# Two-way interleaved Sinkhorn steps on the Vector engine, and a projection phase that runs its matmuls and result copies one chunk late

A Trainium2 kernel in raw Bass, reviewed for correctness before it was run.

## The reference

~~~python
import numpy as np
import jax
import jax.numpy as jnp
def _softmax(x, axis=-1):
    return jax.nn.softmax(x, axis=axis)
def _gelu(x):
    return jax.nn.gelu(x, approximate=True)
def _silu(x):
    return jax.nn.silu(x)
def _sigmoid(x):
    return jax.nn.sigmoid(x)
def _layernorm(x, axis=-1, eps=1e-05):
    m = jnp.mean(x, axis=axis, keepdims=True)
    v = jnp.var(x, axis=axis, keepdims=True)
    return (x - m) / jnp.sqrt(v + eps)
def _scatter_add(tgt, idx, src, axis=0):
    return tgt.at[idx].add(src)
def _segment_sum(src, seg, n):
    return jax.ops.segment_sum(src, seg, n)
kernel_name = 'mk_macaron_d1_jaxref_r2_dce682'
def setup_inputs(seed: int=0):
    np.random.seed(seed)
    _w = jnp.asarray
    def _L0_attn_setup():
        import jax, jax.numpy as jnp
        import numpy as np
        import math
        D_MODEL = 1024
        D_STATE = 16
        EXPAND = 2
        D_INNER = D_MODEL * EXPAND
        DT_RANK = math.ceil(D_MODEL / 16)
        BATCH, SEQ_LEN = (2, 256)
        key = jax.random.key(seed)
        ks = jax.random.split(key, 6)
        x = jax.random.normal(ks[0], (BATCH, SEQ_LEN, D_INNER), dtype=jnp.float32)
        A_log = jnp.log(jax.random.uniform(ks[1], (D_INNER, D_STATE), minval=0.5, maxval=16.0, dtype=jnp.float32))
        D = jnp.ones((D_INNER,), dtype=jnp.float32)
        x_proj_w = 0.02 * jax.random.normal(ks[2], (DT_RANK + 2 * D_STATE, D_INNER), dtype=jnp.float32)
        dt_init_std = DT_RANK ** (-0.5)
        dt_proj_w = jax.random.uniform(ks[3], (D_INNER, DT_RANK), minval=-dt_init_std, maxval=dt_init_std, dtype=jnp.float32)
        dt = jnp.exp(jax.random.uniform(ks[4], (D_INNER,), dtype=jnp.float32) * (math.log(0.1) - math.log(0.001)) + math.log(0.001))
        dt = jnp.clip(dt, 0.0001, None)
        dt_proj_b = dt + jnp.log(-jnp.expm1(-dt))
        return {'x': x, 'A_log': A_log, 'D': D, 'x_proj_w': x_proj_w, 'dt_proj_w': dt_proj_w, 'dt_proj_b': dt_proj_b}
    _L0_attn_in = _L0_attn_setup()
    def _L0_ffn_setup():
        import jax, jax.numpy as jnp
        import numpy as np
        N_STREAMS = 4
        DIM = 512
        SINKHORN_ITERS = 50
        SINKHORN_TAU = 0.1
        RMS_EPS = 1.1920929e-07
        def sinkhorn_log(logits, num_iters=SINKHORN_ITERS, tau=SINKHORN_TAU):
            Z = logits / tau
            u0 = jnp.zeros(Z.shape[:-1], Z.dtype)
            v0 = jnp.zeros_like(u0)
            def step(carry, _):
                u, v = carry
                u = -jax.nn.logsumexp(Z + v[..., None, :], axis=-1)
                v = -jax.nn.logsumexp(Z + u[..., :, None], axis=-2)
                return ((u, v), None)
            (u, v), _ = jax.lax.scan(step, (u0, v0), None, length=num_iters)
            return jnp.exp(Z + u[..., :, None] + v[..., None, :])
        key = jax.random.key(seed)
        ks = jax.random.split(key, 6)
        B, T = (4, 1024)
        n, C = (N_STREAMS, DIM)
        wd = n * C
        x = jax.random.normal(ks[0], (B, T, wd), dtype=jnp.float32)
        W_res = 0.01 * jax.random.normal(ks[1], (n * n, wd), dtype=jnp.float32)
        W_pre = 0.01 * jax.random.normal(ks[2], (n, wd), dtype=jnp.float32)
        W_post = 0.01 * jax.random.normal(ks[3], (n, wd), dtype=jnp.float32)
        H_res_base = jnp.full((n, n), -0.5, dtype=jnp.float32)
        H_res_base = H_res_base.at[jnp.arange(n), jnp.arange(n)].set(0.0)
        H_pre_base = jnp.zeros((n,), dtype=jnp.float32).at[0].set(1.0)
        H_post_base = jnp.zeros((n,), dtype=jnp.float32)
        gate = jnp.array([5.0], dtype=jnp.float32)
        W_branch = 1.0 / np.sqrt(C) * jax.random.normal(ks[4], (C, C), dtype=jnp.float32)
        return {'x': x, 'W_res': W_res, 'W_pre': W_pre, 'W_post': W_post, 'H_res_base': H_res_base, 'H_pre_base': H_pre_base, 'H_post_base': H_post_base, 'gate': gate, 'W_branch': W_branch}
    _L0_ffn_in = _L0_ffn_setup()
    _d = {'L0_attn_x': _L0_attn_in['x'], 'L0_attn_A_log': _L0_attn_in['A_log'], 'L0_attn_D': _L0_attn_in['D'], 'L0_attn_x_proj_w': _L0_attn_in['x_proj_w'], 'L0_attn_dt_proj_w': _L0_attn_in['dt_proj_w'], 'L0_attn_dt_proj_b': _L0_attn_in['dt_proj_b'], 'L0_ffn_W_res': _L0_ffn_in['W_res'], 'L0_ffn_W_pre': _L0_ffn_in['W_pre'], 'L0_ffn_W_post': _L0_ffn_in['W_post'], 'L0_ffn_H_res_base': _L0_ffn_in['H_res_base'], 'L0_ffn_H_pre_base': _L0_ffn_in['H_pre_base'], 'L0_ffn_H_post_base': _L0_ffn_in['H_post_base'], 'L0_ffn_gate': _L0_ffn_in['gate'], 'L0_ffn_W_branch': _L0_ffn_in['W_branch']}
    _x0 = _d['L0_attn_x']
    _d['L0_attn_x'] = jax.random.normal(jax.random.fold_in(jax.random.key(seed), 1), (2, 2048, 2048), dtype=_x0.dtype)
    del _x0
    return _d
def reference(L0_attn_x, L0_attn_A_log, L0_attn_D, L0_attn_x_proj_w, L0_attn_dt_proj_w, L0_attn_dt_proj_b, L0_ffn_W_res, L0_ffn_W_pre, L0_ffn_W_post, L0_ffn_H_res_base, L0_ffn_H_pre_base, L0_ffn_H_post_base, L0_ffn_gate, L0_ffn_W_branch):
    def _L0_attn_ref(x, A_log, D, x_proj_w, dt_proj_w, dt_proj_b):
        import jax, jax.numpy as jnp
        import numpy as np
        import math
        D_MODEL = 1024
        D_STATE = 16
        EXPAND = 2
        D_INNER = D_MODEL * EXPAND
        DT_RANK = math.ceil(D_MODEL / 16)
        BATCH, SEQ_LEN = (2, 256)
        A = -jnp.exp(A_log)
        xp = jnp.einsum('bld,rd->blr', x, x_proj_w)
        dt_in = xp[..., :DT_RANK]
        B = xp[..., DT_RANK:DT_RANK + D_STATE]
        C = xp[..., DT_RANK + D_STATE:]
        dt = jax.nn.softplus(jnp.einsum('blr,dr->bld', dt_in, dt_proj_w) + dt_proj_b)
        dA = jnp.exp(dt[..., None] * A)
        dBx = dt[..., None] * B[:, :, None, :] * x[..., None]
        def step(h, inp):
            dA_t, dBx_t, C_t = inp
            h = dA_t * h + dBx_t
            y = jnp.einsum('bdn,bn->bd', h, C_t)
            return (h, y)
        h0 = jnp.zeros((x.shape[0], D_INNER, D_STATE), dtype=x.dtype)
        _, ys = jax.lax.scan(step, h0, (jnp.moveaxis(dA, 1, 0), jnp.moveaxis(dBx, 1, 0), jnp.moveaxis(C, 1, 0)))
        y = jnp.moveaxis(ys, 0, 1) + D * x
        return y
    def _L0_ffn_ref(x, W_res, W_pre, W_post, H_res_base, H_pre_base, H_post_base, gate, W_branch):
        import jax, jax.numpy as jnp
        import numpy as np
        N_STREAMS = 4
        DIM = 512
        SINKHORN_ITERS = 50
        SINKHORN_TAU = 0.1
        RMS_EPS = 1.1920929e-07
        def sinkhorn_log(logits, num_iters=SINKHORN_ITERS, tau=SINKHORN_TAU):
            Z = logits / tau
            u0 = jnp.zeros(Z.shape[:-1], Z.dtype)
            v0 = jnp.zeros_like(u0)
            def step(carry, _):
                u, v = carry
                u = -jax.nn.logsumexp(Z + v[..., None, :], axis=-1)
                v = -jax.nn.logsumexp(Z + u[..., :, None], axis=-2)
                return ((u, v), None)
            (u, v), _ = jax.lax.scan(step, (u0, v0), None, length=num_iters)
            return jnp.exp(Z + u[..., :, None] + v[..., None, :])
        B, T, nC = x.shape
        n = N_STREAMS
        C = nC // n
        x_norm = x * jax.lax.rsqrt(jnp.mean(x * x, axis=-1, keepdims=True) + RMS_EPS)
        H_res_logits = (x_norm @ W_res.T).reshape(B, T, n, n) + H_res_base
        H_pre_logits = x_norm @ W_pre.T + H_pre_base
        H_post_logits = x_norm @ W_post.T + H_post_base
        H_res = sinkhorn_log(H_res_logits)
        H_pre = jax.nn.softmax(H_pre_logits, axis=-1)
        H_post = jax.nn.softmax(H_post_logits, axis=-1)
        g = jax.nn.sigmoid(gate)[0]
        I = jnp.eye(n, dtype=H_res.dtype)
        H_res = (1.0 - g) * I + g * H_res
        x_streams = x.reshape(B, T, n, C)
        x_pre = jnp.einsum('btnc,btn->btc', x_streams, H_pre)
        y = x_pre @ W_branch
        x_mixed = jnp.einsum('btij,btjc->btic', H_res, x_streams)
        y_distributed = jnp.einsum('btc,btn->btnc', y, H_post)
        return (x_mixed + y_distributed).reshape(B, T, nC)
    x = L0_attn_x
    x = x + 0.5 * _L0_ffn_ref(_layernorm(x, axis=-1), L0_ffn_W_res, L0_ffn_W_pre, L0_ffn_W_post, L0_ffn_H_res_base, L0_ffn_H_pre_base, L0_ffn_H_post_base, L0_ffn_gate, L0_ffn_W_branch)
    x = x + _L0_attn_ref(_layernorm(x, axis=-1), L0_attn_A_log, L0_attn_D, L0_attn_x_proj_w, L0_attn_dt_proj_w, L0_attn_dt_proj_b)
    x = x + 0.5 * _L0_ffn_ref(_layernorm(x, axis=-1), L0_ffn_W_res, L0_ffn_W_pre, L0_ffn_W_post, L0_ffn_H_res_base, L0_ffn_H_pre_base, L0_ffn_H_post_base, L0_ffn_gate, L0_ffn_W_branch)
    return x
_drawn_inputs = setup_inputs
def setup_inputs(seed=0):
    import zlib
    import numpy as np
    out = dict(_drawn_inputs(seed))
    spreads = {'L0_attn_D': (1.0, 0.2), 'L0_ffn_H_post_base': (0.0, 0.8)}
    factors = {}
    for name, (base, spread) in spreads.items():
        noise = np.random.default_rng([zlib.crc32(name.encode()), seed]).standard_normal(out[name].shape)
        drawn = base * np.exp(spread * noise) if base else spread * noise
        out[name] = jnp.asarray(drawn.astype(out[name].dtype))
    for name, factor in factors.items():
        out[name] = (out[name] * factor).astype(out[name].dtype)
    return out
~~~

## The kernel before

This version passed the check below.

Parts that the change does not touch are left out, as marked.

~~~python
from contextlib import ExitStack
import concourse.bass as bass
from concourse import mybir
F32 = mybir.dt.float32
ALU = mybir.AluOpType
ACT = mybir.ActivationFunctionType
AX = mybir.AxisListType
P = 128
BATCH, SEQ, D = 2, 2048, 2048
TOKENS = BATCH * SEQ
STREAMS = 4
W = D // STREAMS
KB = W // P
DT = D // P
TPR = P // STREAMS
Q = 4
GT = Q * TPR
G = 8
R = G * Q
BLOCKS = TOKENS // (G * GT)
GH = 2 * G
HALVES = TOKENS // (GH * GT)
RING = 4
S = 16
RANK = 64
NP = RANK + 2 * S
NL = 24
T = 512
CHUNKS = TOKENS // T
CPB = SEQ // T
LN_EPS = 1e-5
RMS_EPS = 1.1920929e-07
TAU_INV = 10.0
ITERS_PER_ABSORB = 7
ABSORBS = 7
ASKS = 6 + 2 * ABSORBS
STEPS = 22 + (6 * ITERS_PER_ABSORB - 1) * ABSORBS
EXP_AND_LN = "natural_log_exp_and_others"
ONE, TWO = 1, 2
C_IDENT = 0
C_HALF = C_IDENT + P
C_SEL = C_HALF + 8
C_STREAM = C_SEL + Q * P
C_TOKEN = C_STREAM + STREAMS
C_COLS = C_TOKEN + TPR
class Memory:
    def __init__(self, nc, ctx, tag):
        self.nc, self.ctx, self.tag = nc, ctx, tag
    def sb(self, name, shape):
        return self.ctx.enter_context(self.nc.sbuf_tensor(f"{self.tag}_{name}", shape, F32))
    def ps(self, name, shape):
        return self.ctx.enter_context(self.nc.psum_tensor(f"{self.tag}_{name}", shape, F32))
def signals(nc, ctx, tag, names, pairs=("stored",)):
    s = {n: ctx.enter_context(nc.semaphore(f"{tag}_{n}")) for n in names}
    for n in pairs:
        s[n] = [ctx.enter_context(nc.semaphore(f"{tag}_{n}{h}")) for h in range(2)]
    return s
class Chain:
    def __init__(self, eng, sem, base):
        self.eng, self.sem, self.base, self.steps = eng, sem, base, 0
    def done(self, ins):
        ins.then_inc(self.sem, 1)
        self.steps += 1
    def wait(self):
        self.eng.wait_ge(self.sem, self.base + self.steps)
    def then(self, ins):
        self.done(ins)
        self.wait()
def bcast(ap, shape):
    return ap.broadcast_to(shape)
def row_statistics(nc, e, m, s, rows, b, rms):
    V = nc.vector
    with e.Fori(0, G // 2, 1) as gg:
        for h in range(2):
            e.wait_ge(s["loaded"][h], 16 + (b * (G // 2) + gg + 1) * 16)
            for q in range(Q):
                r = (gg * 2 + h) * Q + q
                V.bn_stats(m.bn[:, bass.ds(r, 1), :], rows[:, bass.ds((b % 2) * R + r, 1), :]).then_inc(s["bn"], 1)
    e.wait_ge(s["bn"], b * R + R)
    c = Chain(e, s["stat"], b * (28 if rms else 20))
    c.done(V.tensor_tensor(m.mvc[:, 0, :], m.bn[:, :, 1], m.bn[:, :, 4], ALU.add))
    c.done(V.tensor_tensor(m.dev[:, :], m.bn[:, :, 1], m.bn[:, :, 4], ALU.subtract))
    c.then(V.tensor_tensor(m.dev2[:, :], m.bn[:, :, 2], m.bn[:, :, 5], ALU.add))
    c.then(V.tensor_tensor(m.dev[:, :], m.dev[:, :], m.dev[:, :], ALU.mult))
    c.then(V.scalar_tensor_tensor(m.mvc[:, 1, :], m.dev[:, :], W / 4, m.dev2[:, :], ALU.mult, ALU.add))
    c.done(V.transpose(m.mT[:, 0, :], m.mvc[:, 0, :]))
    c.then(V.transpose(m.mT[:, 1, :], m.mvc[:, 1, :]))
    mT = m.mT[:, 0, :].rearrange("p (t j) -> p t j", j=STREAMS)
    vT = m.mT[:, 1, :].rearrange("p (t j) -> p t j", j=STREAMS)
    dT = m.dT[:, :].rearrange("p (t j) -> p t j", j=STREAMS)
# ... lines 91 to 97 left out
    c.then(V.tensor_reduce(m.var8[:, :], dT, AX.X, ALU.add))
    V.tensor_scalar(m.ve[:, :], m.var8[:, :], 1.0 / D, LN_EPS, ALU.mult, ALU.add).then_inc(s["ve"], 1)
    e.wait_ge(s["pow"], (b * 2 if rms else b) + 1)
    if rms:
        c.then(V.tensor_scalar(m.var8[:, :], m.var8[:, :], 1.0 / D, None, ALU.mult))
        c.then(V.tensor_tensor(m.t8[:, :], m.var8[:, :], m.pow1[:, :], ALU.mult))
        c.then(V.tensor_tensor(m.t8[:, :], m.t8[:, :], m.pow1[:, :], ALU.mult))
        V.tensor_scalar(m.msq[:, :], m.t8[:, :], RMS_EPS, None, ALU.add).then_inc(s["ve"], 1)
        e.wait_ge(s["pow"], b * 2 + 2)
        c.done(V.tensor_tensor(rstd, m.pow1[:, :], m.pow2[:, :], ALU.mult))
# ... lines 108 to 124 left out
def load_groups(sp, s, rows, src):
# ... lines 126 to 134 left out
    with sp.Fori(G, BLOCKS * G // 2, 1) as i:
        for h in range(2):
            sp.wait_ge(s["tp_full"], (i * 2 + h - 2 * G + 1) * KB)
            load(i * 2 + h, h)
def rows_of(x, n):
# ... lines 140 to 153 left out
def pool_roots(nc, e, m, s, b, rms):
    e.wait_ge(s["ve"], (b * 2 if rms else b) + 1)
    nc.gpsimd.tensor_tensor(m.pow1[:, :], m.ve[:, :], m.minus_half, ALU.pow).then_inc(s["pow"], 1)
    if rms:
        e.wait_ge(s["ve"], b * 2 + 2)
        nc.gpsimd.tensor_tensor(m.pow2[:, :], m.msq[:, :], m.minus_half, ALU.pow).then_inc(s["pow"], 1)
def ffn_program(nc, tag, s, src, dst, consts, w_logit, base, gate, w_branch):
    with ExitStack() as ctx:
        m = Memory(nc, ctx, tag)
        V, A, PE, POOL = nc.vector, nc.scalar, nc.tensor, nc.gpsimd
# ... lines 164 to 203 left out
        def _(sp):
            sp.dma_start(const[:, :], consts).then_inc(s["const"], 16)
            sp.dma_start(wl[:, :, :], w_logit).then_inc(s["weights"], 16)
            sp.dma_start(wb[:, :, :], w_branch).then_inc(s["weights"], 16)
            sp.dma_start(base_b[:, :], base.partition_broadcast(P)).then_inc(s["weights"], 16)
            sp.dma_start(gate_b[:, :], gate.partition_broadcast(P)).then_inc(s["weights"], 16)
            load_groups(sp, s, xh, src)
            def load_again(n, h):
# ... lines 212 to 214 left out
            for h in range(2):
                sp.sem_inc(s["again"][h], 16)
            sp.wait_ge(s["logits"], TWO + HALVES * GH)
            for n in range(RING):
                load_again(n, n % 2)
            with sp.Fori(RING // 2, GH // 2, 1) as i:
                for h in range(2):
                    sp.wait_ge(s["stored"][h], (i - RING // 2) * 16 + 32)
                    load_again(i * 2 + h, h)
        def slot_rows(n):
            return (ring, (n % RING) * Q) if n < GH else (xh, (n - GH) * Q)
        @block.gpsimd
        def _(pool):
            pool.wait_ge(s["const"], 16)
            with pool.Fori(0, BLOCKS, 1) as b:
                pool_roots(nc, pool, m, s, b, True)
            def build_pre(n, h, half):
                pool.wait_ge(s["coef"], half + 1)
                pool.wait_ge(s["xp_full"], n + 1)
                POOL.tensor_tensor(
                    pre_blk[:, h, :, :], bcast(token_mask.unsqueeze(1), [P, Q, TPR]),
                    bcast(m5[:, :, bass.ds(n, 1), 4], [P, Q, TPR]), ALU.mult).then_inc(s["pre_blk"], 1)
            def build_mix(n, h):
                pool.wait_ge(s["blk_free"], n + 1)
# ... lines 239 to 243 left out
                POOL.tensor_tensor(
                    post_blk[:, h, :, :], bcast(ident.unsqueeze(2), [P, P, 4]),
                    bcast(h_post[:, bass.ds(n, 1), :], [P, P, 4]), ALU.mult).then_inc(s["post_blk"], 1)
            build_pre(0, 0, 0)
            for half in range(HALVES):
# ... lines 249 to 259 left out
        def _(pe):
            pe.wait_ge(s["const"], 16)
            pe.wait_ge(s["weights"], 64)
            pe.sem_inc(s["logits"], TWO)
            pe.sem_inc(s["xp_full"], TWO)
            pe.sem_inc(s["y_full"], ONE)
            def logits(half):
                for g in range(GH + 1):
                    n = half * GH + g
                    if g < GH:
                        pe.wait_ge(s["norm"], n * Q + Q)
                        for k in range(KB):
                            pe.wait_ge(s["xT_in"], n * KB + k + 1)
                            for q in range(Q):
                                mm = PE.transpose(tp[k][:, q * P:(q + 1) * P],
                                                  xh[:, g * Q + q, k * P:(k + 1) * P], ident)
                            mm.then_inc(s["tp_full"], 1)
                    if g >= 1:
                        pe.wait_ge(s["xT_in"], KB + n * KB)
                        pe.wait_ge(s["lg_in"], n)
                        for d in range(DT):
                            mm = PE.matmul(lp[:, :], xT[:, (g - 1) % 2, d, :], wl[:, d, :],
                                           start=(d == 0), stop=(d == DT - 1))
                        mm.then_inc(s["logits"], 1)
            def coefficients_to_rows(half):
                pe.wait_ge(s["h5"], half + 1)
                for q in range(Q):
                    pe.wait_ge(s["rp_free"], half * Q + q + 1)
                    PE.matmul(rp[:, :], sel[:, q, :], h5[:, :, :, :].rearrange("p g i j -> p (g i j)"),
                              start=True, stop=True).then_inc(s["rp_full"], 1)
            def mix(half):
                def pre_mix(n):
# ... lines 292 to 296 left out
                    for k in range(KB):
                        for q in range(Q):
                            mm = PE.matmul(xp[:, k * GT + q * TPR:k * GT + (q + 1) * TPR],
                                           rows[:, r + q, k * P:(k + 1) * P], pre_blk[:, n % 2, q, :],
                                           start=True, stop=True)
                    mm.then_inc(s["xp_full"], 1)
                def branch(n):
                    pe.wait_ge(s["xpT_in"], ONE + n + 1)
                    pe.wait_ge(s["y_in"], n + 1)
                    for k in range(KB):
                        mm = PE.matmul(yp[:, :], xpT[:, k * GT:(k + 1) * GT], wb[:, k, :],
                                       start=(k == 0), stop=(k == KB - 1))
                    mm.then_inc(s["y_full"], 1)
                def mix_rows(n, q):
                    rows, r = slot_rows(n)
# ... lines 312 to 318 left out
                    PE.matmul(op[q % 2][:, :], post_blk[:, n % 2, q * TPR:(q + 1) * TPR, :]
                              .rearrange("p t i -> p (t i)"), y_sb[:, n % 2, :],
                              start=False, stop=True).then_inc(s["o_full"], 1)
                begin, end = half * GH, (half + 1) * GH
                pre_mix(begin)
# ... lines 324 to 339 left out
        def _(act):
            act.preload_act_table_set(EXP_AND_LN)
            act.wait_ge(s["weights"], 64)
            A.activation(ge[:, :], gate_b[:, :], ACT.Exp, scale=-1.0).then_inc(s["gate"], 1)
            act.sem_inc(s["xT_in"], KB)
# ... lines 345 to 351 left out
            def transposed(n, h):
                act.wait_ge(s["logits"], n + 1)
                for k in range(KB):
                    act.wait_ge(s["tp_full"], n * KB + k + 1)
                    A.activation(xT[:, h, k::KB, :],
                                 tp[k][:, :].rearrange("p (n j) -> p j n", j=STREAMS),
                                 ACT.Copy).then_inc(s["xT_in"], 1)
            def logits_in(n):
                act.wait_ge(s["logits"], TWO + n + 1)
                A.activation(lg[:, bass.ds(n, 1), :], lp[:, :].unsqueeze(1), ACT.Copy).then_inc(s["lg_in"], 1)
            def normalise_group(n):
                act.wait_ge(s["row"], n // G + 1)
                for q in range(Q):
                    normalise(nc, m, xh[:, bass.ds((n % GH) * Q + q, 1), :], n * Q + q).then_inc(s["norm"], 1)
            def pair(n, first=False, begin=False, end=False):
                if begin:
                    normalise_group(n)
# ... lines 369 to 383 left out
            def softmax_functions(half):
                for i, (out, in_, f) in enumerate(
                        [(hp[:, :, :], hp[:, :, :], ACT.Exp)]
                        + [(tmp[:, :, :], z[:, :, :], ACT.Exp), (sm[:, :, :], sm[:, :, :], ACT.Ln)] * 2
                        + [(pr[:, :, :], z[:, :, :], ACT.Exp)]):
                    act.wait_ge(s["ask"], half * ASKS + i + 1)
                    A.activation(out, in_, f).then_inc(s["given"], 1)
            def absorb_functions(half, a):
                act.wait_ge(s["ask"], half * ASKS + 6 + a * 2 + 1)
                A.activation(luv[:, :, :, :], uv[:, :, :, :], ACT.Ln).then_inc(s["given"], 1)
                act.wait_ge(s["ask"], half * ASKS + 6 + a * 2 + 2)
                A.activation(pr[:, :, :], z[:, :, :], ACT.Exp).then_inc(s["given"], 1)
            def pre_mixed(n):
                act.wait_ge(s["xp_full"], TWO + n + 1)
                act.wait_ge(s["y_full"], n + 1)
                A.activation(xpT[:, :], xp[:, :], ACT.Copy).then_inc(s["xpT_in"], 1)
            def branched(n, h):
                act.wait_ge(s["y_full"], ONE + n + 1)
                A.activation(y_sb[:, h, :], yp[:, :], ACT.Copy).then_inc(s["y_in"], 1)
            def mixed(n, h, half, last=False, ahead=True):
                rows, r = (ring, (n % RING) * Q) if half == 0 else (xh, (n - GH) * Q)
                if half == 0 and ahead:
# ... lines 406 to 414 left out
                act.sem_inc(s["blk_free"], 1)
                act.wait_ge(s["o_out"], TWO + n * Q + Q)
                act.wait_ge(s["stored"][h], (n // 2 + 1) * 16)
                act.dma_start(rows_of(dst, n), rows[:, bass.ds(r, Q), :]).then_inc(s["stored"][h], 16)
            for b in range(BLOCKS // 2):
                pair(b * G, first=(b == 0), begin=True)
# ... lines 421 to 446 left out
            mixed(GH - 1, 1, 0, last=True, ahead=False)
            pre_mixed(GH)
            branched(GH, 0)
            with act.Fori(GH // 2, GH - 1, 1) as i:
                for h in range(2):
                    mixed(i * 2 + h, h, 1)
            mixed(2 * GH - 2, 0, 1)
            mixed(2 * GH - 1, 1, 1, last=True)
            for h in range(2):
                act.wait_ge(s["stored"][h], 16 + 16 * GH)
        @block.vector
        def _(dve):
            dve.wait_ge(s["weights"], 64)
            dve.wait_ge(s["const"], 16)
            dve.sem_inc(s["rp_free"], ONE)
            c0 = Chain(dve, s["setup"], 0)
            dve.wait_ge(s["gate"], 1)
            c0.then(V.tensor_scalar(gs[:, :], ge[:, :], 1.0, None, ALU.add))
            c0.then(V.reciprocal(ge[:, :], gs[:, :]))
            c0.then(V.tensor_scalar(g_half[:, :], ge[:, :], 0.5, None, ALU.mult))
            c0.then(V.tensor_scalar(i_half[:, :], ge[:, :], -0.5, 0.5, ALU.mult, ALU.add))
            g4 = [P, GH, 4, 4]
            def by_row(t):
                return t[:, :, :].rearrange("p g (i j) -> p g i j", i=4)
            def by_col(t):
                return t[:, :, :].rearrange("p g (i j) -> p g j i", i=4)
            def over(v):
                return bcast(v.unsqueeze(3), g4)
            def weights_of(half):
                groups = slice(half * GH, (half + 1) * GH)
                c = Chain(dve, s["sink"], half * STEPS)
                asked = 0
                def ask(ins):
                    nonlocal asked
                    ins.then_inc(s["ask"], 1)
                    asked += 1
                    dve.wait_ge(s["given"], half * ASKS + asked)
                dve.wait_ge(s["lg_in"], ONE + (half + 1) * GH)
                lh = lg[:, groups, :]
                c.then(V.tensor_tensor(lh, lh, bcast(base_b[:, :].unsqueeze(1), [P, GH, NL]), ALU.add))
                pp = lg[:, groups, 16:24].rearrange("p g (s n) -> p g s n", s=2)
                hv = hp[:, :, :].rearrange("p (g s) n -> p g s n", s=2)
                c.then(V.tensor_reduce(hpm[:, :], pp, AX.X, ALU.max))
                ask(V.tensor_tensor(hv, pp, bcast(hpm[:, :].rearrange("p (g s) -> p g s", s=2)
                                                  .unsqueeze(3), [P, GH, 2, 4]), ALU.subtract))
                c.then(V.tensor_reduce(hpm[:, :], hp[:, :, :], AX.X, ALU.add))
                c.then(V.reciprocal(hpm[:, :], hpm[:, :]))
                c.then(V.tensor_tensor(hp[:, :, :], hp[:, :, :],
                                       bcast(hpm[:, :].unsqueeze(2), [P, 2 * GH, 4]), ALU.mult))
                c.then(V.tensor_scalar(z[:, :, :], lg[:, groups, 0:16], TAU_INV, None, ALU.mult))
                for view in (by_row, by_col):
                    c.then(V.tensor_reduce(sm[:, :, :], view(z), AX.X, ALU.max))
                    ask(V.tensor_tensor(view(z), view(z), over(sm[:, :, :]), ALU.subtract))
                    ask(V.tensor_reduce(sm[:, :, :], view(tmp), AX.X, ALU.add))
                    ins = V.tensor_tensor(view(z), view(z), over(sm[:, :, :]), ALU.subtract)
                    if view is by_row:
                        c.then(ins)
                ins.then_inc(s["ask"], 1)
                first = c.steps
                def absorb(a):
                    dve.wait_ge(s["given"], half * ASKS + 6 + a * 2)
                    ca = Chain(dve, s["sink"], half * STEPS + first + a * (6 * ITERS_PER_ABSORB - 1))
                    for i in range(ITERS_PER_ABSORB):
                        if i:
                            ca.then(V.tensor_tensor(by_row(tmp), by_row(pr),
                                                    bcast(uv[:, 1, :, :].unsqueeze(2), g4), ALU.mult))
                        ca.then(V.tensor_reduce(sm[:, :, :], by_row(tmp if i else pr), AX.X, ALU.add))
                        ca.then(V.reciprocal(uv[:, 0, :, :], sm[:, :, :]))
                        ca.then(V.tensor_tensor(by_row(tmp), by_row(pr), over(uv[:, 0, :, :]), ALU.mult))
                        ca.then(V.tensor_reduce(sm[:, :, :], by_col(tmp), AX.X, ALU.add))
                        ins = V.reciprocal(uv[:, 1, :, :], sm[:, :, :])
                        if i < ITERS_PER_ABSORB - 1:
                            ca.then(ins)
                    ins.then_inc(s["ask"], 1)
                    dve.wait_ge(s["given"], half * ASKS + 6 + a * 2 + 1)
                    ca.then(V.tensor_tensor(by_row(z), by_row(z), over(luv[:, 0, :, :]), ALU.add))
                    V.tensor_tensor(by_row(z), by_row(z), bcast(luv[:, 1, :, :].unsqueeze(2), g4),
                                    ALU.add).then_inc(s["ask"], 1)
                    assert ca.steps == 6 * ITERS_PER_ABSORB - 1, ca.steps
                if half == 0:
                    with dve.Fori(0, 2, 1) as a:
                        absorb(a)
                    row_statistics(nc, dve, m, s, xh, BLOCKS - 1, True)
                    with dve.Fori(2, ABSORBS, 1) as a:
                        absorb(a)
                else:
                    with dve.Fori(0, ABSORBS, 1) as a:
                        absorb(a)
                c.steps += (6 * ITERS_PER_ABSORB - 1) * ABSORBS
                dve.wait_ge(s["given"], half * ASKS + ASKS)
                c.done(V.tensor_copy(h5[:, :, 4, :], hv[:, :, 0, :]))
                c.done(V.tensor_scalar(h_post[:, groups, :], hv[:, :, 1, :], 0.5, None, ALU.mult))
                V.tensor_scalar(h5[:, :, 0:4, :].rearrange("p g i j -> p g (i j)"), pr[:, :, :],
                                g_half[:, 0:1], None, ALU.mult).then_inc(s["h5"], 1)
                for q in range(Q):
                    dve.wait_ge(s["rp_full"], half * Q + q + 1)
                    c.then(V.tensor_tensor(rep[:, :, :], rp[:, :].rearrange("p (n j) -> p n j", j=4),
                                           bcast(stream_mask.unsqueeze(1), [P, GH * 5, 4]), ALU.mult))
                    dve.sem_inc(s["rp_free"], 1)
                    c.then(V.tensor_reduce(m5[:, q, groups, :].rearrange("p g i -> p (g i)"),
                                           rep[:, :, :], AX.X, ALU.add))
                mh = m5[:, :, groups, :]
                ms = m.row[:, 3, half * GH * Q:(half + 1) * GH * Q]
                std = m.row[:, 4, half * GH * Q:(half + 1) * GH * Q]
                c.then(V.tensor_tensor(mh, mh, bcast(
                    ms.rearrange("p (g q) -> p q g", q=Q).unsqueeze(3), [P, Q, GH, 5]), ALU.mult))
                c.then(V.scalar_tensor_tensor(dsc[:, :], ms, i_half[:, 0:1], std, ALU.mult, ALU.add))
                c.then(V.tensor_tensor(dm[:, :, :, :],
                                       bcast(dsc[:, :].rearrange("p (g q) -> p q g", q=Q).unsqueeze(3), [P, Q, GH, 4]),
                                       bcast(stream_mask.unsqueeze(1).unsqueeze(1), [P, Q, GH, 4]), ALU.mult))
                mx = m5[:, :, groups, 0:4]
                V.tensor_tensor(mx, mx, dm[:, :, :, :], ALU.add).then_inc(s["coef"], 1)
                assert asked == 5 and c.steps == STEPS, (asked, c.steps)
            with dve.Fori(0, BLOCKS - 1, 1) as b:
# ... lines 561 to 563 left out
FFN_SIGNALS = ["const", "weights", "coef", "blk_free", "pre_blk", "mix_blk", "post_blk", "norm", "norm_again",
# ... lines 565 to 567 left out
def project_program(nc, tag, s, src, normed, projected, consts, w_proj):
    with ExitStack() as ctx:
        m = Memory(nc, ctx, tag)
        V, A, PE = nc.vector, nc.scalar, nc.tensor
# ... lines 572 to 577 left out
        CG = T // GT
# ... lines 579 to 582 left out
        block = ctx.enter_context(nc.Block())
        FOUR = len(tp)
        @block.sync
        def _(sp):
            sp.dma_start(const[:, :], consts[:, 0:C_SEL]).then_inc(s["const"], 16)
            sp.dma_start(wp[:, :, :], w_proj).then_inc(s["weights"], 16)
            load_groups(sp, s, xh, src)
        @block.gpsimd
        def _(pool):
            pool.wait_ge(s["const"], 16)
            with pool.Fori(0, BLOCKS, 1) as b:
                pool_roots(nc, pool, m, s, b, False)
        @block.vector
        def _(dve):
            dve.wait_ge(s["const"], 16)
            with dve.Fori(0, BLOCKS, 1) as b:
                row_statistics(nc, dve, m, s, xh, b, False)
        @block.tensor
        def _(pe):
            pe.wait_ge(s["const"], 16)
            pe.wait_ge(s["weights"], 16)
            for b in range(BLOCKS):
                for g in range(G):
                    n = b * G + g
                    pe.wait_ge(s["norm"], n * Q + Q)
                    for k in range(KB):
                        pe.wait_ge(s["xT_in"], n * KB + k + 1)
                        for q in range(Q):
                            mm = PE.transpose(tp[k][:, q * P:(q + 1) * P],
                                              xh[:, (b % 2) * R + g * Q + q, k * P:(k + 1) * P], ident)
                        mm.then_inc(s["tp_full"], 1)
                    if g % CG == CG - 1:
                        c = n // CG
                        pe.wait_ge(s["xT_in"], FOUR + (n + 1) * KB)
                        pe.wait_ge(s["proj_in"], c + 1)
                        for d in range(DT):
                            mm = PE.matmul(pp[c % 2][:, :], wp[:, d, :], xT[:, d, c % 2, :],
                                           start=(d == 0), stop=(d == DT - 1))
                        mm.then_inc(s["proj_full"], 1)
        @block.scalar
        def _(act):
            act.sem_inc(s["xT_in"], FOUR)
            act.sem_inc(s["proj_in"], TWO)
            act.sem_inc(s["stored"][0], 16)
            act.sem_inc(s["stored"][0], 16)
            act.sem_inc(s["stored"][1], 16)
            def normalise_group(n):
                act.wait_ge(s["row"], n // G + 1)
                for q in range(Q):
                    normalise(nc, m, xh[:, bass.ds((n % (2 * G)) * Q + q, 1), :],
                              n * Q + q).then_inc(s["norm"], 1)
            with act.Fori(0, BLOCKS, 1) as b:
                normalise_group(b * G)
                normalise_group(b * G + 1)
                for h in range(2):
                    c = b * 2 + h
                    for g in range(CG):
                        n = c * CG + g
                        if h * CG + g + 2 < G:
                            normalise_group(n + 2)
                        for k in range(KB):
                            act.wait_ge(s["tp_full"], n * KB + k + 1)
                            if g == 0 and k == 0:
                                act.wait_ge(s["stored"][0], (c + 1) * 16)
                                act.wait_ge(s["proj_in"], c + 1)
                            A.activation(xT[:, k::KB, h, g * GT:(g + 1) * GT],
                                         tp[k][:, :].rearrange("p (n j) -> p j n", j=STREAMS),
                                         ACT.Copy).then_inc(s["xT_in"], 1)
                    act.wait_ge(s["xT_in"], FOUR + (c + 1) * CG * KB)
                    act.dma_start(normed[bass.ts(c, DT * P), :].rearrange("(d p) t -> p d t", p=P),
                                  xT[:, :, h, :]).then_inc(s["stored"][0], 16)
                    act.wait_ge(s["proj_full"], c + 1)
                    act.wait_ge(s["stored"][1], (c + 1) * 16)
                    A.activation(proj[:, :], pp[h][:, :], ACT.Copy).then_inc(s["proj_in"], 1)
                    act.wait_ge(s["proj_in"], TWO + c + 1)
                    act.dma_start(projected[:, bass.ts(c, T)], proj[:, :]).then_inc(s["stored"][1], 16)
            act.wait_ge(s["stored"][0], 32 + 16 * CHUNKS)
            act.wait_ge(s["stored"][1], 16 + 16 * CHUNKS)
PROJECT_SIGNALS = ["const", "weights", "norm", "tp_full", "xT_in", "proj_full", "proj_in",
                   "bn", "stat", "ve", "pow", "row"]
C_CHAN = S + 2
PE_STATES = (5, 10, 15)
DVE_STATES = tuple(n for n in range(S) if n not in PE_STATES)
NPE, NDVE = len(PE_STATES), len(DVE_STATES)
HSLOTS = 8
GSLOTS = 4
ASLOTS = 3
SCAN_CREDIT = 4
PIECE = 2 * S // (DT // 2)
B_LOADS = 16 * (S // PIECE)
C_LOADS = 16 * (1 + S // PIECE)
K = CHUNKS * DT
def scan_program(nc, tag, s, x_in, normed, projected, x_out, consts, channels, w_dt, keep):
    with ExitStack() as ctx:
        m = Memory(nc, ctx, tag)
        V, A, PE, POOL = nc.vector, nc.scalar, nc.tensor, nc.gpsimd
        ident = m.sb("ident", [P, P])
        keep_sb = m.sb("keep", [P, K])
        bc = m.sb("bc", [P, 2, 2 * S, T])
        dt_in = m.sb("dt_in", [RANK, 2, T])
# ... lines 683 to 722 left out
        def _(sp):
            def load(k, h):
                sp.wait_ge(s["diag"], k + 1)
                sp.dma_start(chan[:, h, :], channels[bass.ts(k % DT, P), :]).then_inc(s["params"][h], 16)
                sp.dma_start(wdt[:, h, :], w_dt[bass.ts(k % DT, RANK), :]).then_inc(s["params"][h], 16)
                sp.wait_ge(s["skip"], k + 1)
                sp.dma_start(xn[:, h, :], normed[bass.ts(k, P), :]).then_inc(s["xn"][h], 16)
                sp.wait_ge(s["turned"], k + 1)
                sp.dma_start(x_blk[:, h, :, :], token_block(x_tok, k)).then_inc(s["x_blk"][h], 16)
            def load_dt_in(c):
                sp.dma_start(dt_in[:, bass.ds(c % 2, 1), :],
                             projected[0:RANK, bass.ts(c, T)].unsqueeze(1)).then_inc(s["chunk"], 16)
            def load_states(c, i, signal):
                sp.dma_start(bc[:, bass.ds(c % 2, 1), bass.ds(i * PIECE, PIECE), :],
                             projected[bass.ds(RANK + i * PIECE, PIECE), bass.ts(c, T)]
                             .unsqueeze(0).unsqueeze(0).partition_broadcast(P)).then_inc(signal, 16)
            sp.dma_start(ident[:, :], consts[:, C_IDENT:C_IDENT + P]).then_inc(s["const"], 16)
            sp.dma_start(keep_sb[:, :], keep).then_inc(s["const"], 16)
            load_dt_in(0)
            for i in range(DT // 2):
# ... lines 743 to 760 left out
        def _(act):
# ... lines 762 to 780 left out
            def copy_u(k):
                act.wait_ge(s["u"], k + 1)
                act.wait_ge(s["u_turned"], k + 1)
                A.activation(u_sb[:, :], u[:, :], ACT.Copy).then_inc(s["u_in"], 1)
            def copy_turned_u(k):
                act.wait_ge(s["u_turned"], ONE + k + 1)
                act.wait_ge(s["bx_pe"], ONE + k * NPE)
                A.activation(u_time[:, :, :].rearrange("p a c -> p (a c)"), turned_u[:, :],
                             ACT.Copy).then_inc(s["u_time"], 1)
            def step(k, h, first=False, last=False):
                act.wait_ge(s["neg_a"], k + 1)
                act.wait_ge(s["neg_dt"], ONE + k + 1)
# ... lines 793 to 817 left out
            def copy_sum(k, h):
                act.wait_ge(s["summed"], GSLOTS + (k + 1) * S)
                act.wait_ge(s["turned"], TWO + k)
                A.activation(y_sb[:, :], acc[h][:, :], ACT.Copy).then_inc(s["y_in"], 1)
            def copy_turned(k, h):
                act.wait_ge(s["turned"], TWO + k + 1)
                act.wait_ge(s["stored"][h], (k // 2) * 16 + 16)
                A.activation(o_sb[:, h, :, :].rearrange("p a c -> p (a c)"), turned[:, :],
                             ACT.Copy).then_inc(s["turned_in"], 1)
                act.wait_ge(s["turned_in"], k + 1)
                act.dma_start(token_block(out_tok, k), o_sb[:, h, :, :]).then_inc(s["stored"][h], 16)
            softplus_abs(0, 0)
            softplus_relu(0, 0)
# ... lines 831 to 840 left out
            for h in range(2):
                act.wait_ge(s["stored"][h], 16 + 16 * K // 2)
        @block.vector
        def _(dve):
# ... lines 845 to 848 left out
            dve.sem_inc(s["diag"], TWO)
            dve.wait_ge(s["const"], 32)
            def make_neg_dt(k, h):
                dve.wait_ge(s["soft"], k * 3 + 3)
# ... lines 853 to 863 left out
            def step(k, h, first=False, last=False):
# ... lines 865 to 869 left out
                def scan(n):
                    U = k * S + n
                    if n == 0:
                        dve.wait_ge(s["first"], k + 1)
                    if n == HSLOTS:
                        dve.wait_ge(s["state"], k * 2 + 2)
# ... lines 876 to 883 left out
                    V.tensor_tensor_scan(hs[:, n % HSLOTS, :], factor, addend,
                                         h_first[:, h, n:n + 1], ALU.mult, ALU.add).then_inc(s["scan"], 1)
                def save(k, half):
                    dve.wait_ge(s["scan"], SCAN_CREDIT + k * S + (half + 1) * HSLOTS)
                    V.tensor_scalar(h_last[:, bass.ds(k % DT, 1), half * HSLOTS:(half + 1) * HSLOTS],
                                    hs[:, :, T - 1].unsqueeze(1), 1.0, None, ALU.mult).then_inc(s["state"], 1)
                dve.wait_ge(s["b"], (k // DT + 1) * B_LOADS)
                dve.wait_ge(s["u_in"], ONE + k + 1)
# ... lines 892 to 896 left out
                V.tensor_scalar(h_first[:, h, :], h_last[:, bass.ds(k % DT, 1), :].rearrange("p a n -> p (a n)"),
                                keep_sb[:, bass.ds(k, 1)], None, ALU.mult).then_inc(s["first"], 1)
                for n in range(S):
                    if n >= 1 and n + 1 in DVE_STATES:
# ... lines 901 to 916 left out
        def _(pool):
            pool.sem_inc(s["scaled"], HSLOTS)
            pool.wait_ge(s["const"], 32)
            def make_b_diag(c):
                k = c * DT
                pool.wait_ge(s["b"], (c + 1) * B_LOADS)
                for j, n in enumerate(PE_STATES):
                    POOL.tensor_tensor(
                        b_diag[:, bass.ds((k // DT) % 2, 1), j, :, :].rearrange("p o a t -> p (o a) t"),
                        bc[:, bass.ds((k // DT) % 2, 1), n, :].rearrange("p o (a t) -> p (o a) t", t=P),
                        bcast(ident[:, :].unsqueeze(1), [P, T // P, P]), ALU.mult).then_inc(s["b_diag"], 1)
            def products(c, begin, end):
                with pool.Fori(begin // 2, end // 2, 1) as i:
                    for h in range(2):
                        k = c * DT + i * 2 + h
                        for n in range(S):
                            U = k * S + n
# ... lines 934 to 948 left out
        def _(pe):
# ... lines 950 to 953 left out
            pe.sem_inc(s["bx_pe"], ONE)
            pe.wait_ge(s["const"], 32)
            def raw_dt(k, h):
                pe.wait_ge(s["params"][h], (k // 2) * 32 + 32)
# ... lines 958 to 1023 left out
SCAN_SIGNALS = ["const", "chunk", "b", "b_diag", "u_in", "u_turned", "u_time", "bx_pe", "turned", "dt_read", "y_in", "turned_in", "neg_a", "dt_raw", "soft",
                "neg_dt", "scan", "decay", "state", "first", "skip", "diag", "bx", "u", "scaled", "summed"]
def build(nc, x, w_logit, base, gate, w_branch, w_proj, channels, w_dt, consts, keep, out):
    def scratch(name, shape):
        return nc.dram_tensor(name, shape, F32, kind="Internal").ap()
# ... lines 1029 to 1052 left out
def kernel(L0_attn_x, L0_attn_A_log, L0_attn_D, L0_attn_x_proj_w, L0_attn_dt_proj_w, L0_attn_dt_proj_b,
# ... lines 1054 to 1076 left out
    aps = {n: nc.dram_tensor(f"{n}_dram", a.shape, F32, kind="ExternalInput").ap() for n, a in arrays.items()}
    out = nc.dram_tensor("out_dram", [TOKENS * STREAMS, W], F32, kind="ExternalOutput").ap()
# ... lines 1079 to 1082 left out
~~~

## The change

In the feed-forward phase, each step of the Sinkhorn absorb loop is split into two halves of eight groups. An instruction then waits only for its own half's predecessor, and the other half fills the Vector pipeline meanwhile. In the projection phase, PE transposes the first group of the next chunk before it runs the previous chunk's sixteen matmuls. The Scalar engine copies and stores that result in the middle of the next chunk. The stores of `normed` get one semaphore per `xT` slot, and the stores of `projected` move to a new semaphore, `sent`.

~~~diff
--- before.py
+++ after.py
@@ -33,9 +33,10 @@
 TAU_INV = 10.0
 ITERS_PER_ABSORB = 7
 ABSORBS = 7
 ASKS = 6 + 2 * ABSORBS
-STEPS = 22 + (6 * ITERS_PER_ABSORB - 1) * ABSORBS
+ABSORB_STEPS = 12 * ITERS_PER_ABSORB - 3
+STEPS = 22 + ABSORB_STEPS * ABSORBS
 EXP_AND_LN = "natural_log_exp_and_others"
 ONE, TWO = 1, 2
 C_IDENT = 0
 C_HALF = C_IDENT + P
@@ -65,8 +66,12 @@
         self.eng.wait_ge(self.sem, self.base + self.steps)
     def then(self, ins):
         self.done(ins)
         self.wait()
+    def both(self, op):
+        for h in range(2):
+            self.eng.wait_ge(self.sem, self.base + self.steps - 1)
+            self.done(op(h))
 def bcast(ap, shape):
     return ap.broadcast_to(shape)
 def row_statistics(nc, e, m, s, rows, b, rms):
     V = nc.vector
@@ -464,9 +469,11 @@
             c0.then(V.tensor_scalar(gs[:, :], ge[:, :], 1.0, None, ALU.add))
             c0.then(V.reciprocal(ge[:, :], gs[:, :]))
             c0.then(V.tensor_scalar(g_half[:, :], ge[:, :], 0.5, None, ALU.mult))
             c0.then(V.tensor_scalar(i_half[:, :], ge[:, :], -0.5, 0.5, ALU.mult, ALU.add))
-            g4 = [P, GH, 4, 4]
+            g4, g4_part = [P, GH, 4, 4], [P, GH // 2, 4, 4]
+            def part(h):
+                return slice(h * GH // 2, (h + 1) * GH // 2)
             def by_row(t):
                 return t[:, :, :].rearrange("p g (i j) -> p g i j", i=4)
             def by_col(t):
                 return t[:, :, :].rearrange("p g (i j) -> p g j i", i=4)
@@ -504,26 +511,31 @@
                 ins.then_inc(s["ask"], 1)
                 first = c.steps
                 def absorb(a):
                     dve.wait_ge(s["given"], half * ASKS + 6 + a * 2)
-                    ca = Chain(dve, s["sink"], half * STEPS + first + a * (6 * ITERS_PER_ABSORB - 1))
+                    ca = Chain(dve, s["sink"], half * STEPS + first + a * ABSORB_STEPS)
                     for i in range(ITERS_PER_ABSORB):
                         if i:
-                            ca.then(V.tensor_tensor(by_row(tmp), by_row(pr),
-                                                    bcast(uv[:, 1, :, :].unsqueeze(2), g4), ALU.mult))
-                        ca.then(V.tensor_reduce(sm[:, :, :], by_row(tmp if i else pr), AX.X, ALU.add))
-                        ca.then(V.reciprocal(uv[:, 0, :, :], sm[:, :, :]))
-                        ca.then(V.tensor_tensor(by_row(tmp), by_row(pr), over(uv[:, 0, :, :]), ALU.mult))
-                        ca.then(V.tensor_reduce(sm[:, :, :], by_col(tmp), AX.X, ALU.add))
-                        ins = V.reciprocal(uv[:, 1, :, :], sm[:, :, :])
+                            ca.both(lambda h: V.tensor_tensor(
+                                by_row(tmp)[:, part(h)], by_row(pr)[:, part(h)],
+                                bcast(uv[:, 1, part(h), :].unsqueeze(2), g4_part), ALU.mult))
+                        ca.both(lambda h: V.tensor_reduce(sm[:, part(h), :], by_row(tmp if i else pr)[:, part(h)],
+                                                          AX.X, ALU.add))
+                        ca.both(lambda h: V.reciprocal(uv[:, 0, part(h), :], sm[:, part(h), :]))
+                        ca.both(lambda h: V.tensor_tensor(
+                            by_row(tmp)[:, part(h)], by_row(pr)[:, part(h)],
+                            bcast(uv[:, 0, part(h), :].unsqueeze(3), g4_part), ALU.mult))
+                        ca.both(lambda h: V.tensor_reduce(sm[:, part(h), :], by_col(tmp)[:, part(h)],
+                                                          AX.X, ALU.add))
                         if i < ITERS_PER_ABSORB - 1:
-                            ca.then(ins)
-                    ins.then_inc(s["ask"], 1)
+                            ca.both(lambda h: V.reciprocal(uv[:, 1, part(h), :], sm[:, part(h), :]))
+                    ca.wait()
+                    V.reciprocal(uv[:, 1, :, :], sm[:, :, :]).then_inc(s["ask"], 1)
                     dve.wait_ge(s["given"], half * ASKS + 6 + a * 2 + 1)
                     ca.then(V.tensor_tensor(by_row(z), by_row(z), over(luv[:, 0, :, :]), ALU.add))
                     V.tensor_tensor(by_row(z), by_row(z), bcast(luv[:, 1, :, :].unsqueeze(2), g4),
                                     ALU.add).then_inc(s["ask"], 1)
-                    assert ca.steps == 6 * ITERS_PER_ABSORB - 1, ca.steps
+                    assert ca.steps == ABSORB_STEPS, ca.steps
                 if half == 0:
                     with dve.Fori(0, 2, 1) as a:
                         absorb(a)
                     row_statistics(nc, dve, m, s, xh, BLOCKS - 1, True)
@@ -531,9 +543,9 @@
                         absorb(a)
                 else:
                     with dve.Fori(0, ABSORBS, 1) as a:
                         absorb(a)
-                c.steps += (6 * ITERS_PER_ABSORB - 1) * ABSORBS
+                c.steps += ABSORB_STEPS * ABSORBS
                 dve.wait_ge(s["given"], half * ASKS + ASKS)
                 c.done(V.tensor_copy(h5[:, :, 4, :], hv[:, :, 0, :]))
                 c.done(V.tensor_scalar(h_post[:, groups, :], hv[:, :, 1, :], 0.5, None, ALU.mult))
                 V.tensor_scalar(h5[:, :, 0:4, :].rearrange("p g i j -> p g (i j)"), pr[:, :, :],
@@ -600,8 +612,15 @@
         @block.tensor
         def _(pe):
             pe.wait_ge(s["const"], 16)
             pe.wait_ge(s["weights"], 16)
+            def project_chunk(c):
+                pe.wait_ge(s["xT_in"], FOUR + (c + 1) * CG * KB)
+                pe.wait_ge(s["proj_in"], c + 1)
+                for d in range(DT):
+                    mm = PE.matmul(pp[c % 2][:, :], wp[:, d, :], xT[:, d, c % 2, :],
+                                   start=(d == 0), stop=(d == DT - 1))
+                mm.then_inc(s["proj_full"], 1)
             for b in range(BLOCKS):
                 for g in range(G):
                     n = b * G + g
                     pe.wait_ge(s["norm"], n * Q + Q)
@@ -610,29 +629,30 @@
                         for q in range(Q):
                             mm = PE.transpose(tp[k][:, q * P:(q + 1) * P],
                                               xh[:, (b % 2) * R + g * Q + q, k * P:(k + 1) * P], ident)
                         mm.then_inc(s["tp_full"], 1)
-                    if g % CG == CG - 1:
-                        c = n // CG
-                        pe.wait_ge(s["xT_in"], FOUR + (n + 1) * KB)
-                        pe.wait_ge(s["proj_in"], c + 1)
-                        for d in range(DT):
-                            mm = PE.matmul(pp[c % 2][:, :], wp[:, d, :], xT[:, d, c % 2, :],
-                                           start=(d == 0), stop=(d == DT - 1))
-                        mm.then_inc(s["proj_full"], 1)
+                    if g % CG == 0 and n:
+                        project_chunk(n // CG - 1)
+            project_chunk(CHUNKS - 1)
         @block.scalar
         def _(act):
             act.sem_inc(s["xT_in"], FOUR)
             act.sem_inc(s["proj_in"], TWO)
             act.sem_inc(s["stored"][0], 16)
-            act.sem_inc(s["stored"][0], 16)
             act.sem_inc(s["stored"][1], 16)
+            act.sem_inc(s["sent"], 16)
             def normalise_group(n):
                 act.wait_ge(s["row"], n // G + 1)
                 for q in range(Q):
                     normalise(nc, m, xh[:, bass.ds((n % (2 * G)) * Q + q, 1), :],
                               n * Q + q).then_inc(s["norm"], 1)
-            with act.Fori(0, BLOCKS, 1) as b:
+            def projected_chunk(c, h):
+                act.wait_ge(s["proj_full"], c + 1)
+                act.wait_ge(s["sent"], (c + 1) * 16)
+                A.activation(proj[:, :], pp[h][:, :], ACT.Copy).then_inc(s["proj_in"], 1)
+                act.wait_ge(s["proj_in"], TWO + c + 1)
+                act.dma_start(projected[:, bass.ts(c, T)], proj[:, :]).then_inc(s["sent"], 16)
+            def block_of_chunks(b, first=False):
                 normalise_group(b * G)
                 normalise_group(b * G + 1)
                 for h in range(2):
                     c = b * 2 + h
@@ -642,24 +662,26 @@
                             normalise_group(n + 2)
                         for k in range(KB):
                             act.wait_ge(s["tp_full"], n * KB + k + 1)
                             if g == 0 and k == 0:
-                                act.wait_ge(s["stored"][0], (c + 1) * 16)
+                                act.wait_ge(s["stored"][h], (b + 1) * 16)
                                 act.wait_ge(s["proj_in"], c + 1)
                             A.activation(xT[:, k::KB, h, g * GT:(g + 1) * GT],
                                          tp[k][:, :].rearrange("p (n j) -> p j n", j=STREAMS),
                                          ACT.Copy).then_inc(s["xT_in"], 1)
+                        if g == 2 and not (first and h == 0):
+                            projected_chunk(c - 1, 1 - h)
                     act.wait_ge(s["xT_in"], FOUR + (c + 1) * CG * KB)
                     act.dma_start(normed[bass.ts(c, DT * P), :].rearrange("(d p) t -> p d t", p=P),
-                                  xT[:, :, h, :]).then_inc(s["stored"][0], 16)
-                    act.wait_ge(s["proj_full"], c + 1)
-                    act.wait_ge(s["stored"][1], (c + 1) * 16)
-                    A.activation(proj[:, :], pp[h][:, :], ACT.Copy).then_inc(s["proj_in"], 1)
-                    act.wait_ge(s["proj_in"], TWO + c + 1)
-                    act.dma_start(projected[:, bass.ts(c, T)], proj[:, :]).then_inc(s["stored"][1], 16)
-            act.wait_ge(s["stored"][0], 32 + 16 * CHUNKS)
-            act.wait_ge(s["stored"][1], 16 + 16 * CHUNKS)
-PROJECT_SIGNALS = ["const", "weights", "norm", "tp_full", "xT_in", "proj_full", "proj_in",
+                                  xT[:, :, h, :]).then_inc(s["stored"][h], 16)
+            block_of_chunks(0, first=True)
+            with act.Fori(1, BLOCKS, 1) as b:
+                block_of_chunks(b)
+            projected_chunk(CHUNKS - 1, 1)
+            for h in range(2):
+                act.wait_ge(s["stored"][h], 16 + 16 * BLOCKS)
+            act.wait_ge(s["sent"], 16 + 16 * CHUNKS)
+PROJECT_SIGNALS = ["const", "weights", "norm", "tp_full", "xT_in", "proj_full", "proj_in", "sent",
                    "bn", "stat", "ve", "pow", "row"]
 C_CHAN = S + 2
 PE_STATES = (5, 10, 15)
 DVE_STATES = tuple(n for n in range(S) if n not in PE_STATES)
~~~

## The check

The check is the build for the chip, then a run in the instruction-level simulator with its race detector on. The run must end, and the outputs must be finite and agree with the reference within bounds. The ways it can end:

A. it passes
B. a data race: two accesses to the same memory (SBUF, PSUM or DRAM) that nothing orders, a PSUM bank conflict among them
C. a semaphore race: a wait that different increments can meet, or an increment or clear that is not ordered with a wait and can change what the wait sees
D. deadlock or hang: instructions wait on each other for ever, whether the build finds the cycle, the simulator stops, or the run times out
E. NaN or inf turns up in an output or on the way
F. wrong values: finite, but they differ from the reference by more than the check allows
G. a read of memory that was never written or still holds another tile's data, or an access out of bounds
H. the build refuses the kernel: no space, an operand or instruction that the hardware rules do not allow, or a check of the builder such as low-precision accumulation
I. the chip stops the program with an error

## The review, before the run

**Partial waits in `both` (riskiest).** Let s steps be issued on entry. Half 0 waits for `base + s - 1` and half 1 for `base + s`. The last two issued steps are the previous operation's half 0 and half 1, so each half waits for its own predecessor. One older instruction stays in flight, always on the other half.

The wait assumes that Vector increments arrive in issue order. The Vector queue is strict FIFO, and PE already waits on partial counts of ACT's back-to-back `xT_in` increments.

**Data under that overlap.** `part(h)` gives groups 0–7 and 8–15, which are disjoint contiguous columns of `tmp`, `sm`, `pr` and `uv`. Each RAW is exactly two steps back and is waited for. The WARs are further back: `sm` is rewritten by the column reduce four steps after its reciprocal read it, and `tmp` is rewritten four steps after the column reduce read it. All are covered.

**Entry and exit of `absorb`.** The first wait is `base - 1`, with `first` already positive, so it is trivially met. The real guard is `dve.wait_ge(s["given"], ...)`, which follows an `ask` raised by the last reader of `sm` and the last writer of `z`. At the end `ca.wait()` drains all steps before the full-width reciprocal into `uv[:, 1]`, so ACT's `Ln` sees both halves.

**Counts.** Iteration 0 has 5 pairs, iterations 1–5 have 6 and iteration 6 has 5. That makes 10 + 60 + 10 = 80 steps, plus one `ca.then`, so 81 = 12·7 − 3. `STEPS` is 22 + 567 = 589, and the second half starts at that base. Both asserts hold. The `ask` count is unchanged.

**Shapes.** The broadcasts go from [P,8,1,4] and [P,8,4,1] to [P,8,4,4], and the reduce outputs are [P,8,4]. The rank is as before. `by_row(tmp)[:, part(h)]` gives two indices to a 4-D view, which relies on numpy-like indexing. The arithmetic is unchanged.

**Projection, PE side.** CG = 4, KB = 4, `BLOCKS` = 4, `CHUNKS` = 8. `project_chunk(c)` runs after the transposes of group n = 4(c+1). Its wait, `FOUR + (c+1)*16`, equals the last transpose's wait n·4 + 4, so it adds no new dependency. `proj_in >= c+1` means chunk c−2 has left `pp[c % 2]`. The trailing `project_chunk(CHUNKS - 1)` completes the eight.

**Projection, ACT side.** `projected_chunk(c - 1, 1 - h)` comes after the copies of group 4c+2. PE issues that matmul group before the transposes of 4c+1, so there is no cycle. The bank index (c−1) % 2 equals 1−h. Chunk 0 of the first block is skipped by `first and h == 0`, and chunk 7 is handled after the loop.

**Reuse of `xT` slot h.** The store of chunk c−2 leaves `stored[h]` at 16 + 16b, and the wait is `(b + 1) * 16`. The matmul of c−2 is covered by `proj_in >= c+1`, since exactly chunks 0..c−2 have been copied by then. That copy was issued in chunk c−1, so the wait can be met. PE reads slot 1−h while ACT fills slot h.

**`proj` and `sent`.** After c stores `sent` is 16 + 16c, and the wait is `(c + 1) * 16`. One store is in flight at a time, and the same holds for each `stored[h]`. The final waits are 16 + 64 = 80 per slot and 16 + 128 = 144 for `sent`, both exact. `sent` is in `PROJECT_SIGNALS`.

**Loop indices.** `Fori(1, BLOCKS, 1)` makes the smallest chunk passed 1, so `bass.ts(c, T)` stays in range. Subtraction inside a symbolic offset already occurs as `(n - GH) * Q`. Row loads still depend on `tp_full`, whose order is unchanged. `tp` and `pp` are separate PSUM tensors, as before.

The place that deserves the least trust is `self.base + self.steps - 1` in `both`, because it leaves a Vector instruction in flight at almost every step. The column split closes it.

Chances: A 90%, B 3%, C 2%, D 1%, E 0.5%, F 1%, G 0.5%, H 1.5%, I 0.5%.

Forecast: A.

## The result

The version passed the check.

## An earlier try

An earlier version of this change failed with a semaphore race:

~~~text
SemaphoreRace: Activation (I-8063) waits for semaphore $188 project_stored0 >= 48, which can be met by Activation (I-7707) (incremented it to 48) and also by Activation (I-7758) (incremented it to 64): on hardware the wait may pass after either.
~~~

From that version to this one:

~~~diff
--- before.py
+++ after.py
@@ -632,60 +632,61 @@
                         mm.then_inc(s["tp_full"], 1)
                     if g % CG == 0 and n:
                         project_chunk(n // CG - 1)
             project_chunk(CHUNKS - 1)
         @block.scalar
         def _(act):
             act.sem_inc(s["xT_in"], FOUR)
             act.sem_inc(s["proj_in"], TWO)
             act.sem_inc(s["stored"][0], 16)
-            act.sem_inc(s["stored"][0], 16)
             act.sem_inc(s["stored"][1], 16)
+            act.sem_inc(s["sent"], 16)
             def normalise_group(n):
                 act.wait_ge(s["row"], n // G + 1)
                 for q in range(Q):
                     normalise(nc, m, xh[:, bass.ds((n % (2 * G)) * Q + q, 1), :],
                               n * Q + q).then_inc(s["norm"], 1)
             def projected_chunk(c, h):
                 act.wait_ge(s["proj_full"], c + 1)
-                act.wait_ge(s["stored"][1], (c + 1) * 16)
+                act.wait_ge(s["sent"], (c + 1) * 16)
                 A.activation(proj[:, :], pp[h][:, :], ACT.Copy).then_inc(s["proj_in"], 1)
                 act.wait_ge(s["proj_in"], TWO + c + 1)
-                act.dma_start(projected[:, bass.ts(c, T)], proj[:, :]).then_inc(s["stored"][1], 16)
+                act.dma_start(projected[:, bass.ts(c, T)], proj[:, :]).then_inc(s["sent"], 16)
             def block_of_chunks(b, first=False):
                 normalise_group(b * G)
                 normalise_group(b * G + 1)
                 for h in range(2):
                     c = b * 2 + h
                     for g in range(CG):
                         n = c * CG + g
                         if h * CG + g + 2 < G:
                             normalise_group(n + 2)
                         for k in range(KB):
                             act.wait_ge(s["tp_full"], n * KB + k + 1)
                             if g == 0 and k == 0:
-                                act.wait_ge(s["stored"][0], (c + 1) * 16)
+                                act.wait_ge(s["stored"][h], (b + 1) * 16)
                                 act.wait_ge(s["proj_in"], c + 1)
                             A.activation(xT[:, k::KB, h, g * GT:(g + 1) * GT],
                                          tp[k][:, :].rearrange("p (n j) -> p j n", j=STREAMS),
                                          ACT.Copy).then_inc(s["xT_in"], 1)
                         if g == 2 and not (first and h == 0):
                             projected_chunk(c - 1, 1 - h)
                     act.wait_ge(s["xT_in"], FOUR + (c + 1) * CG * KB)
                     act.dma_start(normed[bass.ts(c, DT * P), :].rearrange("(d p) t -> p d t", p=P),
-                                  xT[:, :, h, :]).then_inc(s["stored"][0], 16)
+                                  xT[:, :, h, :]).then_inc(s["stored"][h], 16)
             block_of_chunks(0, first=True)
             with act.Fori(1, BLOCKS, 1) as b:
                 block_of_chunks(b)
             projected_chunk(CHUNKS - 1, 1)
-            act.wait_ge(s["stored"][0], 32 + 16 * CHUNKS)
-            act.wait_ge(s["stored"][1], 16 + 16 * CHUNKS)
-PROJECT_SIGNALS = ["const", "weights", "norm", "tp_full", "xT_in", "proj_full", "proj_in",
+            for h in range(2):
+                act.wait_ge(s["stored"][h], 16 + 16 * BLOCKS)
+            act.wait_ge(s["sent"], 16 + 16 * CHUNKS)
+PROJECT_SIGNALS = ["const", "weights", "norm", "tp_full", "xT_in", "proj_full", "proj_in", "sent",
                    "bn", "stat", "ve", "pow", "row"]
 C_CHAN = S + 2
 PE_STATES = (5, 10, 15)
 DVE_STATES = tuple(n for n in range(S) if n not in PE_STATES)
 NPE, NDVE = len(PE_STATES), len(DVE_STATES)
 HSLOTS = 8
 GSLOTS = 4
 ASLOTS = 3
 SCAN_CREDIT = 4
~~~

## Which parts matter

Each of these was run through the same check:

- the change without its part at lines 604 to 621 (from `for b in range(BLOCKS):`) of the kernel before: passed the check

## Why

**Stores of `normed` out of `xT`.** This is the place where an earlier try failed. There, every `normed` store raised `stored[0]`, which started at 32. Chunk 2, whose copies fill slot 0 again, waited for `(c + 1) * 16` = 48.

By then ACT had issued the stores of chunks 0 and 1. Nothing had waited for the first before the second was issued. Increments of either store, or some of each, could make the value 48. If some of them were chunk 1's, the copies could overwrite slot 0 while chunk 0's store was still reading it. That is the reported race: 48 from one store, 64 from the other.

The passing version raises `stored[h]`, one semaphore per slot. Each starts at 16, and the wait is `act.wait_ge(s["stored"][h], (b + 1) * 16)`. At block 1, slot 0, it needs 32, and only chunk 0's store can supply that. The next store on the same semaphore is issued after this wait, so each has at most one store in flight.

**Stores of `projected`.** They moved to `sent`, because `stored[1]` now belongs to slot 1. `projected_chunk` waits for `(c + 1) * 16` before it overwrites `proj`. With c earlier stores `sent` ends at 16 + 16c, so the previous store must have landed. Leaving these stores on `stored[1]` would have mixed two streams on one semaphore (not run).

**PE's reads of `xT`.** Before refilling a slot, ACT also waits for `proj_in >= c + 1`. That means TWO plus the copies of chunks 0 to c−2. Each copy waited for `proj_full`, which the last matmul of its chunk raises. So the matmuls that read the slot are finished, and ACT issued the needed copy during chunk c−1.

**PE's late matmuls.** The run without the part at lines 604 to 621 passed. So ACT's delayed copy passes the check with PE's old order too.

The opposite pairing, PE's new order with ACT's old order, would deadlock by count (not run). In PE's code the transposes of group 8 precede `project_chunk(1)`, and they wait for `norm`. In ACT's old code the wait for `proj_full` of chunk 1 precedes `normalise_group(b * G)` of block 1, which supplies group 8. Each would wait for the other. Placing `projected_chunk(c - 1, 1 - h)` at `g == 2` of the next chunk avoids this.

**Sinkhorn halves.** `both` waits for `self.base + self.steps - 1`, so all steps but the latest are done. The predecessor of each half is two steps back. The step left in flight touches the other eight groups. `sm` and `tmp` are overwritten four steps after their readers.

A wait for one less would have left the predecessor unordered (not run). At the end `ca.wait()` drains both halves before the full-width reciprocal reads `sm`. Without it both halves of the column reduce could still be in flight (not run).

**Step counts.** An absorb has 5 + 5·6 + 5 = 40 pairs and one full step. That is 81, equal to `ABSORB_STEPS`, and the two asserts tie it to `STEPS`. A base that is too low would make the second half's waits pass early.

**Not settled.** The kernel before used the same shared `stored[0]` and passed. There, ACT waited for `projected` store c−1 between `normed` store c and the next refill, and that `projected` store had been issued after `normed` store c−1. This may have ordered the pair for the detector, but no run shows it. The `both` part was never left out on its own.

## On a chip

The pass does not show on silicon that Vector increments arrive in issue order, which the wait one short of the full count needs; the Trainium skill's PSUM page ("PSUM — Partial Sum Buffer") calls the Vector queue strict FIFO, and nothing shown measures this pattern. For the stores, the skill's DMA page ("DMA: Bandwidth & Descriptors") asks for one semaphore per in-flight slot, which the code now follows.

## The review in hindsight

The review forecast a pass and was right. Its deciding steps were the count behind `both` ("The last two issued steps are the previous operation's half 0 and half 1") and the line "One store is in flight at a time, and the same holds for each `stored[h]`". The second is exactly the property that the earlier try lacked.

The review gave its least trust to `self.base + self.steps - 1`. The only failure shown, that of the earlier try, was in the store semaphores, which it settled in a few short sentences. It did not say why one semaphore per slot is needed: with the earlier try's shared `stored[0]` starting at 32, chunk 2's wait for 48 could be met by either of two stores. Its statement that PE's new order adds no cycle fits the passing run, and the run with PE's old order passed as well.

## What to carry to other kernels

When a result copy or a store is moved later in a loop, list the DMAs that can be in flight on each semaphore at every wait. If two can be, a count reached by either proves nothing about the one that matters, so give each buffer slot its own semaphore. Recheck this even for a semaphore whose own lines did not change, because moving other waits can change what was ordered. When a wait is relaxed to one short of the full count, show that the increments arrive in issue order and that the step left in flight touches disjoint data, and drain it before any full-width reader or writer.
